# A change to a kernel

A Trainium2 kernel in raw Bass. Each change is traced through the code before it is run; then its result is given, and at the end why.

## The inputs

From the reference program:

~~~python
kernel_name = 'mk_xattn_ffn_d4_seqx_r8_6f6f52'
~~~

The reference program's inputs, by name, type and shape:

~~~text
x: float32 [4, 256, 256]
ctx_2048: float32 [4, 256, 256]
mask_BxSx4224_bf0: bool [4, 256, 528]
L0_xattn_Wq: float32 [256, 256]
L0_xattn_Wk: float32 [64, 256]
L0_xattn_Wv: float32 [64, 256]
L0_xattn_Wfc: float32 [256, 256]
L0_xattn_bfc: float32 [256]
L0_ffn_gate_w: float32 [256, 8]
L0_ffn_w1: float32 [8, 256, 128]
L0_ffn_b1: float32 [8, 128]
L0_ffn_w2: float32 [8, 128, 256]
L0_ffn_b2: float32 [8, 256]
L0_ffn_shared_w1: float32 [256, 256]
L0_ffn_shared_b1: float32 [256]
L0_ffn_shared_w2: float32 [256, 256]
L0_ffn_shared_b2: float32 [256]
L1_xattn_wq: float32 [256, 256]
L1_xattn_wk: float32 [256, 256]
L1_xattn_wv: float32 [256, 256]
L1_xattn_wo: float32 [256, 256]
L1_ffn_w1: float32 [1024, 256]
L1_ffn_w2: float32 [256, 1024]
L2_xattn_Wq: float32 [256, 256]
L2_xattn_Wk: float32 [256, 256]
L2_xattn_Wv: float32 [256, 256]
L2_ffn_W_fc: float32 [1024, 256]
L2_ffn_W_proj: float32 [256, 1024]
L3_xattn_Wq: float32 [256, 256]
L3_xattn_bq: float32 [256]
L3_xattn_Wkv: float32 [256, 512]
L3_xattn_bkv: float32 [512]
L3_xattn_Wp: float32 [256, 256]
L3_xattn_bp: float32 [256]
L3_ffn_router_w: float32 [256, 8]
L3_ffn_w1: float32 [8, 256, 1024]
L3_ffn_w2: float32 [8, 512, 256]
L3_ffn_w_gate: float32 [256, 1024]
L3_ffn_w_up: float32 [256, 1024]
L3_ffn_w_down: float32 [1024, 256]
~~~

## The kernel

This version passes the check below. Parts that the changes do not touch are left out, as marked.

~~~python
from contextlib import ExitStack
import numpy as np
import concourse.bass as bass
from concourse import mybir
F32 = mybir.dt.float32
BF16 = mybir.dt.bfloat16
U8, U16 = mybir.dt.uint8, mybir.dt.uint16
U32 = mybir.dt.uint32
I32 = mybir.dt.int32
ACT = mybir.ActivationFunctionType
ALU = mybir.AluOpType
AX = mybir.AxisListType
P = 128
BATCH, SEQ, D = 4, 256, 256
TOK = BATCH * SEQ
NT = TOK // P
NC = D // P
HALF = TOK // 2
PARTS = 3
MAGIC = 1.5 * 2.0 ** 23
LN_EPS = 1e-5
class Core:
    def __init__(self, nc, ctx):
        self.nc, self.ctx, self.serial, self.used, self.old = nc, ctx, 0, [], []
        self.X = self.sb(ctx, "X", [P, NT, D], F32)
        self.XN = self.sb(ctx, "XN", [P, NT, D], F32)
        self.XT = self.sb(ctx, "XT", [P, NC, TOK], F32)
        self.W2E = self.sb(ctx, "W2E", [P, 8, 4 * D], F32)
        both = self.W2E[:, :, :].rearrange("p e n -> p (e n)")
        self.CT = both[:, 0:NC * TOK].rearrange("p (c t) -> p c t", c=NC)
        self.W = [self.sb(ctx, "W0", [P, 5632], F32)[:, :], both[:, NC * TOK:NC * TOK + 5632]]
        self.identf = self.sb(ctx, "identf", [P, P], F32)
        self.identb = self.sb(ctx, "identb", [P, P], BF16)
        self.iota8 = self.sb(ctx, "iota8", [P, 8], F32)
        self.ln_eps = self.sb(ctx, "ln_eps", [P, 1], F32)
        self.magic = self.sb(ctx, "magic", [P, 2], F32)
        self.ST = self.sb(ctx, "ln_st", [P, NT, 6], F32)
        self.PS = ctx.enter_context(nc.psum_tensor("PS", [P, 8, 512], F32))
# ... lines 39 to 44 stand in the diff
    def sem(self, name):
        self.serial += 1
        handle = self.nc.alloc_semaphore(f"{name}_{self.serial}")
        self.used.append(handle)
        return handle
    def recycle(self):
        self.old, self.used = self.used, []
    def take_old(self):
        old, self.old = self.old, []
        return old
    def release(self, handles):
        for handle in handles:
            self.nc.release_semaphore(handle)
    def row_stats(self, dve, t):
        return dve.bn_stats(self.ST[:, t, :], self.X[:, t, :])
    def bank(self, b):
        return self.PS[:, b, :]
    def bank_bf16(self, b):
        return self.PS[:, b, :].bitcast(BF16)
class Chain:
    def __init__(self, eng, sem):
        self.eng, self.sem, self.n = eng, sem, 0
    def __call__(self, ins):
        self.n += 1
        ins.then_inc(self.sem, 1)
        self.eng.wait_ge(self.sem, self.n)
def setup(core, dram):
    nc = core.nc
    zeroed, made, iota_done = (core.sem(n) for n in ("zeroed", "made", "iota_done"))
    loaded = [core.sem(f"loaded{i}") for i in range(4)]
    with ExitStack() as ctx:
        iota_i = core.sb(ctx, "iota_i", [P, 8], I32)
        with nc.Block() as block:
            @block.sync
            def _(sp):
                for i in range(4):
                    sp.dma_start(core.X[:, 2 * i:2 * i + 2, :], dram["x"][2 * i * P:2 * (i + 1) * P, :].rearrange(
                        "(t p) d -> p t d", p=P)).then_inc(loaded[i], 16)
            @block.gpsimd
            def _(pool):
                pool.memset(core.identf[:, :], 0.0).then_inc(zeroed, 1)
                pool.wait_ge(zeroed, 1)
                pool.affine_select(out=core.identf[:, :], in_=core.identf[:, :], compare_op=ALU.not_equal,
                                   fill=1.0, base=0, pattern=[[-1, P]], channel_multiplier=1).then_inc(made, 1)
                pool.iota(iota_i[:, :], pattern=[[1, 8]], base=0, channel_multiplier=0).then_inc(iota_done, 1)
            @block.vector
            def _(dve):
                dve.wait_ge(made, 1)
                dve.tensor_copy(core.identb[:, :], core.identf[:, :])
                dve.wait_ge(iota_done, 1)
                dve.tensor_copy(core.iota8[:, :], iota_i[:, :])
                dve.memset(core.ln_eps[:, :], LN_EPS)
                for i in range(2):
                    dve.memset(core.magic[:, i:i + 1], (MAGIC, -MAGIC)[i])
                for t in range(NT):
                    dve.wait_ge(loaded[t // 2], 16)
                    core.row_stats(dve, t)
            @block.scalar
            def _(act):
                act.preload_act_table_set("sqrt_and_others")
def project_tokens(pe, core, src, Wm, C, first_bank, tiles):
    for t in tiles:
        b, o = first_bank + t // 2, (t % 2) * D
        for c in range(NC):
# ... lines 109 to 120 stand in the diff
        SD = core.sb(ctx, "ln_sd", [P, NT], F32)
        RS = core.sb(ctx, "ln_rs", [P, NT], F32)
        SH = core.sb(ctx, "ln_sh", [P, NT], F32)
        def features(half, c):
            return core.XT[:, c, half * HALF:(half + 1) * HALF], core.bank(2 * half + c)
# ... lines 126 to 141 stand in the diff
                    for th in range(2):
                        project_features(pe, core, core.CT, ahead_features, 0, th, 4 + th)
                for half in range(2):
                    for j in range(HN):
                        t = HN * half + j
                        pe.wait_ge(normed_a if t % 2 else normed_v, t // 2 + 1)
                        for c in range(NC):
                            ins = pe.transpose(core.PS[:, 2 * half + c, j * P:(j + 1) * P],
                                               core.XN[:, t, c * P:(c + 1) * P], core.identf[:, :])
                            if j == HN - 1:
                                ins.then_inc(transposed, 1)
                if ahead_features is not None:
                    for th in range(2):
                        project_features(pe, core, core.CT, ahead_features, 1, th, 6 + th)
            @block.scalar
            def _(act):
                for half in range(2):
                    T = slice(HN * half, HN * half + HN)
                    act.wait_ge(aggr, HN * (half + 1))
                    act.activation(SD[:, T], MV[:, T, 1], ACT.Sqrt, bias=core.ln_eps[:, 0:1]).then_inc(std, 1)
                    act.wait_ge(shift, half + 1)
                    for t in range(HN * half + 1, HN * half + HN, 2):
                        act.activation(core.XN[:, t, :], core.X[:, t, :], ACT.Identity, bias=SH[:, t:t + 1],
                                       scale=RS[:, t:t + 1]).then_inc(normed_a, 1)
                for half in range(2):
                    dst, src = features(half, 0)
                    act.wait_ge(transposed, 2 * half + 1)
                    act.activation(dst, src, ACT.Copy)
            @block.vector
            def _(dve):
                for half in range(2):
                    T = slice(HN * half, HN * half + HN)
                    for t in range(HN * half, HN * half + HN):
                        dve.bn_aggr(MV[:, t, :], core.ST[:, t, :]).then_inc(aggr, 1)
                    dve.wait_ge(std, half + 1)
                    dve.reciprocal(RS[:, T], SD[:, T]).then_inc(rstd, 1)
                    dve.wait_ge(rstd, half + 1)
                    dve.scalar_tensor_tensor(out=SH[:, T], in0=MV[:, T, 0], scalar=-1.0, in1=RS[:, T],
                                             op0=ALU.mult, op1=ALU.mult).then_inc(shift, 1)
                    for t in range(HN * half, HN * half + HN, 2):
                        dve.tensor_scalar(core.XN[:, t, :], core.X[:, t, :], MV[:, t, 0:1], RS[:, t:t + 1],
                                          ALU.subtract, ALU.mult).then_inc(normed_v, 1)
                for half in range(2):
                    dst, src = features(half, 1)
                    dve.wait_ge(transposed, 2 * half + 2)
                    dve.tensor_copy(dst, src)
    core.release(old)
def out_project(core, Wo, bias_dram):
    nc = core.nc
    start, transposed, evacuated, projected, loaded, biased, added = (core.sem(n) for n in (
        "start", "transposed", "evacuated", "projected", "loaded", "biased", "added"))
    with ExitStack() as ctx:
        BB = core.sb(ctx, "bias_all", [P, D], F32)
        with nc.Block() as block:
            @block.sync
            def _(sp):
                sp.dma_start(BB[:, :], bias_dram.partition_broadcast(P)).then_inc(loaded, 16)
# ... lines 199 to 225 left out
            def _(dve):
# ... lines 227 to 230 left out
                dve.wait_ge(loaded, 16)
# ... lines 232 to 246 left out
def attention_l0(core, Wq, Wk, Wv, VE, q8, k8, ones_dram, scale, prefetch):
# ... lines 248 to 257 left out
    shared = []
    for m in range(AHEAD):
        shared.append(("max", m))
        if m in (AHEAD - 9, AHEAD - 1):
            shared.append(("turn_max", (m + 1 - (AHEAD - 8)) // 8))
    after_step = {}
    for s in range(NS):
        events = [("max", 2 * s + AHEAD), ("max", 2 * s + AHEAD + 1)] if 2 * s + AHEAD < NM_ALL else []
        tail_events = []
        if s % 4 == 3 and (s + 5) // 4 < HALVES:
            tail_events.append(("turn_max", (s + 5) // 4))
        if s % STEPS in (2, 6) and s >= STEPS:
            tail_events.append(("turn", 2 * (s // STEPS - 1) + (s % STEPS == 6)))
        after_step[s] = tail_events
        shared += events + tail_events
    shared += [("turn", HALVES - 2), ("turn", HALVES - 1)]
    place_of = {event: n for n, event in enumerate(shared)}
# ... lines 275 to 284 left out
    with ExitStack() as ctx:
# ... lines 286 to 301 left out
        with nc.Block() as block:
            @block.sync
            def _(sp):
# ... lines 305 to 346 left out
                for n in range(HALVES):
                    load_max(n)
                    g = n // 2
                    if n % 2 and g >= 1:
                        if g + RING - 1 < GROUPS:
                            load(g + RING - 1)
                        for dst, src in prefetch[g - 1::GROUPS - 1]:
                            sp.dma_start(dst, src).then_inc(prefetched, 16)
                sp.wait_ge(prefetched, 16 * len(prefetch))
            @block.tensor
            def _(pe):
                def wait_shared(event):
                    n = place_of[event]
                    if n >= 3:
                        kind, i = shared[n - 3]
# ... lines 362 to 399 left out
                for u, (name, oc, m, th) in enumerate(units):
                    Wm, src = (Wk, core.CT) if name == "k" else (Wq, core.XT)
                    for c in range(NC):
                        ins = pe.matmul(core.PS[0:m, u, :], Wm[:, c, oc * P:oc * P + m],
                                        src[:, c, th * HALF:(th + 1) * HALF], start=(c == 0), stop=(c == NC - 1))
# ... lines 405 to 412 left out
                for kind, i in shared[:AHEAD + 2]:
# ... lines 414 to 507 left out
            def _(dve):
# ... lines 509 to 538 left out
                for kind, i in shared:
# ... lines 540 to 543 left out
def project_features(pe, core, src, Wm, oc, th, bank):
    for c in range(NC):
        ins = pe.matmul(core.bank(bank), Wm[:, c, oc * P:(oc + 1) * P], src[:, c, th * HALF:(th + 1) * HALF],
                        start=(c == 0), stop=(c == NC - 1))
    return ins
def attention_l2(core, Wq, Wv, q8, k8, block_mean, zeros, eps, scale, ffn_weights):
# ... lines 550 to 571 left out
    with ExitStack() as ctx:
# ... lines 573 to 599 left out
        with nc.Block() as block:
            @block.sync
            def _(sp):
                def store(T, dst, oc, i, last, stored):
                    sp.wait_ge((high, middle, low)[i], last + 1)
                    sp.dma_start(dst[32 * oc:32 * oc + 32, i], T[:, oc, i, :]).then_inc(stored, 16)
# ... lines 606 to 645 left out
            def _(pe):
# ... lines 647 to 672 left out
                for th in range(2):
                    project_features(pe, core, core.XT, Wq, 0, th, th).then_inc(q_projected, 1)
# ... lines 675 to 680 left out
                for th in range(2):
                    project_features(pe, core, core.XT, Wq, 1, th, 4 + th).then_inc(q_projected, 1)
# ... lines 683 to 685 left out
                project_tokens(pe, core, core.CT, Wv, D, 6, range(4)).then_inc(v_projected, 1)
                pe.wait_ge(scaled, NU)
                project_tokens(pe, core, core.CT, Wv, D, 2, range(4, NT)).then_inc(v_projected, 1)
                pe.wait_ge(logged, NU)
                pe.wait_ge(padded, 32)
                for s, (g, b, kt) in enumerate(steps):
                    if b == 0 and kt == 0:
                        pe.wait_ge(q_in[g % RING], 16 * PARTS * (g // RING + 1))
                        pe.wait_ge(k_in[g % RING], 16 * PARTS * (g // RING + 1))
                    if s >= 2:
                        pe.wait_ge(exped, s - 1)
                    keys = slice(b * SEQ + kt * P, b * SEQ + (kt + 1) * P)
                    q = Q[:, g % RING, :].rearrange("p (j t) -> p j t", t=TOK)
                    k = K[:, g % RING, :].rearrange("p (n t) -> p n t", t=TOK)
                    for j in range(PER):
                        ins = pe.matmul(core.PS[:, 2 * (s % 2) + j // 2, (j % 2) * SEQ:(j % 2 + 1) * SEQ],
                                        k[:, j, keys], q[:, j, b * SEQ:(b + 1) * SEQ], start=True, stop=True)
                    ins.then_inc(scored, 1)
                    if s == MIX_LAG:
                        pe.wait_ge(v_out, 2)
                        pe.wait_ge(zeroed, 1)
                    if s >= MIX_LAG:
                        mix(s - MIX_LAG)
                    if s >= 8 + LAG and (s - LAG) % 8 == 0:
                        turn((s - LAG) // 8 - 1)
                for s in range(NS - MIX_LAG, NS):
                    mix(s)
                turn(GROUPS - 1)
            @block.gpsimd
            def _(pool):
                pool.memset(EP[:, :], eps).then_inc(eps_set, 1)
                pool.memset(VE[:, :, :, :], 0.0).then_inc(cleared, 1)
                pool.wait_ge(cleared, 1)
                pool.memset(VE[:, :, :, 8], 1.0).then_inc(ones, 1)
                for u in range(NU):
                    pool.wait_ge(middle, u + 1)
                    pool.tensor_tensor(part(u, 2), R[:, u % 2, :], part(u, 1), ALU.subtract).then_inc(low, 1)
                def cast_weights(i):
                    if i == 0:
                        for stored in stored_k0:
# ... lines 726 to 731 stand in the diff
                def sign_weights(i):
                    pool.wait_ge(below, 4 * (i + 1))
                    pool.tensor_tensor(ABOVE, ABOVE, BELOW, ALU.subtract).then_inc(signed, 1)
                    if i:
                        pool.wait_ge(w_turned, 16 * i)
                def weight_signs(i):
                    pool.wait_ge(signed, i + 1)
                    pool.tensor_tensor(by_group(QW), by_group(ABOVE), SC[:, :].unsqueeze(2).to_broadcast([P, 32, GROUP]),
                                       ALU.mult).then_inc(weighted, 1)
                def widen(i):
                    pool.wait_ge(w_turned, 16 * (i + 1))
                    pool.tensor_copy(ffn_weights[i].rearrange("p a b -> p (a b)"), QWT)
                for g in range(GROUPS):
                    if g == 1:
                        cast_weights(0)
                    if g == 2:
                        sign_weights(0)
                        weight_signs(0)
                        cast_weights(1)
                    if g == 4:
                        widen(0)
                    if g == 5:
                        sign_weights(1)
                        weight_signs(1)
                    if g == 7:
                        widen(1)
                    for half in range(2):
                        piece = lambda T: T[:, 4 * half:4 * half + 4, PER * R8 * g:PER * R8 * (g + 1)]
                        pool.wait_ge(normed, 2 * g + half + 1)
                        pool.tensor_tensor(piece(core.X), piece(core.X), piece(core.XN), ALU.add).then_inc(x_added, 1)
            @block.scalar
            def _(act):
                def square(u):
                    name, oc, th = units[u]
                    if name == "q":
                        act.wait_ge(q_projected, 2 * oc + th + 1)
                    act.activation(SQ[:, u % 2, :], raw(u), ACT.Square).then_inc(squared, 1)
                act.preload_act_table_set("natural_log_exp_and_others")
                act.wait_ge(eps_set, 1)
# ... lines 771 to 998 left out
    BEFORE = core.sb(ctx, "before", [P, P], F32)
# ... lines 1000 to 1084 left out
def moe_silu(core, ctx, W1, WGU, WD, GW, xs, ys, out):
# ... lines 1086 to 1090 left out
    units = ([("shared", 0, t) for t in range(NT)] + [("block", None, b) for b in range(BLOCKS)]
             + [("shared", 1, t) for t in range(NT)])
# ... lines 1093 to 1103 left out
        core.sem(n) for n in ("scattered", "x_turned", "x_out", "up", "silued", "hidden", "h_turned", "h_out",
                              "down", "y_out", "merged"))
# ... lines 1106 to 1108 left out
    with nc.Block() as block:
# ... lines 1110 to 1139 left out
        def _(pe):
# ... lines 1141 to 1149 left out
            def go_up(u):
# ... lines 1151 to 1158 left out
                for side in range(2):
                    for c in range(NC):
                        if kind == "shared":
                            x = core.XT[:, c, i * P:(i + 1) * P]
                            w = WGU[:, side, c, half * HID:(half + 1) * HID]
# ... lines 1164 to 1177 left out
            def go_down(u):
# ... lines 1179 to 1182 left out
                for k in range(HC):
                    if kind == "shared":
                        w = WD[:, half * HC + k, :]
# ... lines 1186 to 1259 left out
def attention_l1(core, dram, Wq, Wk, Wv, Wo, xs, bv3, VI, SV):
    nc = core.nc
    scale = 1.0 / np.sqrt(D).item()
    with ExitStack() as ctx:
# ... lines 1264 to 1281 left out
        with nc.Block() as block:
            @block.sync
            def _(sp):
                sp.dma_start(VC[:, :, :], dram["ctx"].rearrange("(t p) d -> p t d", p=P)).then_inc(vc_in, 16)
                sp.wait_ge(vc_in, 16)
                for c in range(NC):
                    sp.wait_ge(v3_rounded, c + 1)
                    sp.dma_start_transpose(VI[:, :, c * P:(c + 1) * P], VQ[:, c, :]).then_inc(v3_turned, 16)
# ... lines 1290 to 1292 left out
            def _(pe):
                n = 0
                for Wm in (Wq, Wk):
# ... lines 1296 to 1323 left out
            def _(act):
# ... lines 1325 to 1327 left out
                for n, dst, src in copies():
                    if n % 2 == 0:
                        act.wait_ge(projected, n + 1)
                        act.activation(dst, src, ACT.Copy).then_inc(copied_a, 1)
# ... lines 1332 to 1342 left out
            def _(dve):
# ... lines 1344 to 1348 left out
                for n, dst, src in copies():
                    if n % 2 == 1:
                        dve.wait_ge(projected, n + 1)
                        dve.tensor_copy(dst, src).then_inc(copied_v, 1)
# ... lines 1353 to 1455 left out
def ffn_ternary(core, W1, W2):
# ... lines 1457 to 1459 left out
    with ExitStack() as ctx:
# ... lines 1461 to 1544 left out
        up, once, twice, weights, squared, squared_v, maxed, rooted, rounded, quant, turned, turned_out, down, added = (
            core.sem(n) for n in ("up", "once", "twice", "weights", "squared", "squared_v", "maxed", "rooted",
                                  "rounded", "quant", "turned",
                                  "turned_out", "down", "added"))
        with nc.Block() as block:
            @block.tensor
            def _(pe):
# ... lines 1552 to 1559 left out
                for t in range(NT + 1):
# ... lines 1561 to 1568 left out
                    if t >= 1:
                        u = t - 1
                        pe.wait_ge(turned_out, u + 1)
                        if u == 0:
                            pe.wait_ge(weights, 1)
# ... lines 1574 to 1605 left out
            def _(dve):
                chain = Chain(dve, core.sem("dve_chain"))
                ternary(dve, chain, 1, W2, T2).then_inc(weights, 1)
# ... lines 1609 to 1641 left out
def ffn_relu2(core, W1, W2, bk, k16, experts, spare):
# ... lines 1643 to 1662 left out
    with ExitStack() as ctx:
# ... lines 1664 to 1671 left out
        KR = spare[:, 0:2 * TOK].rearrange("p (t d) -> p t d", d=D)
        KP = core.sb(ctx, "l3_k_parts", [P, PARTS, NT, D], BF16)
        KT = [spare[:, 2 * TOK:3 * TOK].bitcast(BF16).rearrange("p (b n) -> p b n", n=P),
              core.sb(ctx, "l3_k_turned", [P, NT * NC, P], BF16)[:, :, :]]
        SK = core.sb(ctx, "l3_sk", [P, NT, HEADS], F32)
        IV = spare[:, 2 * TOK:2 * TOK + NT * HEADS].rearrange("p (t h) -> p t h", h=HEADS)
# ... lines 1678 to 1681 left out
        with nc.Block() as block:
            @block.sync
            def _(sp):
                for dst, src in experts[:SOON]:
                    sp.dma_start(dst, src).then_inc(core.experts_in, 16)
# ... lines 1687 to 1691 left out
                def store(i):
                    sp.wait_ge(k_turned[i], 16)
                    for c in range(NC):
                        sp.dma_start(k16[8 * c:8 * c + 8, 16 * i:16 * i + 16, :],
# ... lines 1696 to 1702 left out
                for dst, src in experts[SOON:]:
                    sp.dma_start(dst, src).then_inc(core.experts_in, 16)
# ... lines 1705 to 1789 left out
            def _(dve):
# ... lines 1791 to 1801 left out
                        dve.tensor_scalar(SK[:, :, :], SK[:, :, :], 1.0 / 127.0, 1e-8, ALU.mult, ALU.max).then_inc(k_scaled, 1)
                    elif n == 9:
                        dve.wait_ge(k_scaled, 1)
                        dve.reciprocal(IV[:, :, :], SK[:, :, :]).then_inc(k_inverse, 1)
                    elif n <= 13:
                        b = n - 10
                        dve.wait_ge(k_inverse, 1)
                        dve.tensor_tensor(heads(KB, b), heads(KB, b), of_heads(IV, b), ALU.mult).then_inc(k_ratio, 1)
                        dve.wait_ge(k_ratio, b + 1)
                        dve.tensor_scalar(pair(KB, b), pair(KB, b), MAGIC, -MAGIC, ALU.add, ALU.add).then_inc(k_whole, 1)
                        dve.wait_ge(k_whole, b + 1)
                        dve.tensor_tensor(heads(KB, b), heads(KB, b), of_heads(SK, b), ALU.mult).then_inc(k_back, 1)
                    if 12 <= n <= 15:
                        b = n - 12
                        dve.wait_ge(k_high, b + 1)
                        dve.tensor_tensor(pair(KR, b), pair(KB, b), pair(KP[:, 0], b), ALU.subtract).then_inc(k_rest, 1)
                    if 14 <= n <= 17:
                        b = n - 14
                        dve.wait_ge(k_middle, b + 1)
                        dve.tensor_tensor(pair(KP[:, 2], b), pair(KR, b), pair(KP[:, 1], b), ALU.subtract).then_inc(k_low, 1)
                for n, (th, k) in enumerate(units):
                    dve.wait_ge(relued, n + 1)
                    dve.tensor_tensor(H[:, th, k, :], R[:, n % 2, :], R[:, n % 2, :], ALU.mult).then_inc(squared, 1)
                    key_step(n)
                key_step(16)
                key_step(17)
                for th in range(2):
                    T = slice(4 * th, 4 * th + 4)
                    dve.wait_ge(meaned, th + 1)
                    dve.tensor_scalar(MS[:, T], core.PS[:, th, 0:4], 1.0 / HID, EPS, ALU.mult, ALU.add
                                      ).then_inc(eps_added, 1)
                    dve.wait_ge(rooted, th + 1)
                    dve.reciprocal(RS[:, T], RS[:, T]).then_inc(inverted, 1)
                    dve.wait_ge(inverted, th + 1)
                    for t in range(4 * th, 4 * th + 4):
                        dve.wait_ge(down, t + 1)
                        dve.scalar_tensor_tensor(out=core.X[:, t, :], in0=down_bank(t), scalar=RS[:, t:t + 1],
                                                 in1=core.X[:, t, :], op0=ALU.mult, op1=ALU.add).then_inc(added, 1)
                        if t:
                            dve.wait_ge(added, t)
# ... lines 1842 to 1848 stand in the diff
    LN255 = float(np.log(255.0))
    KB = TOK // P
    RING, SRING, ERING, TRING, CRING = 4, 3, 4, 5, 4
    CAST_LAG, LAG, QUICK = 6, 8, 2
    QS = 1.0 / 127.0
    units = [(h, t) for h in range(HEADS) for t in range(NT)]
    NU = len(units)
    by_pool = [True for u in range(NU)]
    cast_before = lambda u, pool: sum(1 for v in range(u) if by_pool[v] == pool)
    q_in = [core.sem(f"q_in{i}") for i in range(RING)]
    turned = [core.sem(f"turned{i}") for i in range(TRING)]
    projected, q_copied, q_maxed, q_scaled, q_inverse, q_ratio, q_whole, q_turned, out_a, out_v = (core.sem(n) for n in (
        "projected", "q_copied", "q_maxed", "q_scaled", "q_inverse", "q_ratio", "q_whole", "q_turned", "out_a", "out_v"))
    cleared, scored, maxed, biased, exped, cast_p, cast_v, mixed, inverted, normed = (core.sem(n) for n in (
        "cleared", "scored", "maxed", "biased", "exped", "cast_p", "cast_v", "mixed", "inverted", "normed"))
    with ExitStack() as ctx:
# ... lines 1865 to 1871 stand in the diff
        EP = core.sb(ctx, "l3_EP", [P, TRING, KB, P, 2], U8)
        ET = core.sb(ctx, "l3_ET", [P, CRING, KB, P], BF16)
        NM = core.sb(ctx, "l3_NM", [P, NU], F32)
        NB = core.sb(ctx, "l3_NB", [P, NU], F32)
        ZS = core.sb(ctx, "l3_ZS", [P, NU], F32)
        RZ = core.sb(ctx, "l3_RZ", [P, NU], F32)
        S = lambda u: core.PS[:, 2 * (u % SRING):2 * (u % SRING) + 2, :].rearrange("p b n -> p (b n)")
        half_of = lambda T, half: T[:, 4 * half:4 * half + 4, :]
        heads = lambda T, half: half_of(T, half).rearrange("p t (h d) -> p (t h) d", d=HD)
        of_heads = lambda T, half: T[:, 4 * half * HEADS:(4 * half + 4) * HEADS]
        scale_of = lambda h, t: SQS[:, t * HEADS + h:t * HEADS + h + 1]
        def wait_cast(eng, u):
            for pool, done in ((True, cast_p), (False, cast_v)):
                if cast_before(u + 1, pool):
                    eng.wait_ge(done, cast_before(u + 1, pool))
        def wait_turned(eng, m):
            eng.wait_ge(turned[m % TRING], 16 * (m // TRING + 1))
        with nc.Block() as block:
            @block.sync
            def _(sp):
                def load_k(h):
                    sp.dma_start(K[0:ROWS, h % RING, :], ks[h]).then_inc(q_in[h % RING], 16)
                def load_q(h):
                    for i in range(PARTS):
                        sp.dma_start(Q[HD * i:HD * (i + 1), h % RING, :], QT[HD * (h % 8):HD * (h % 8 + 1), h // 8, :]
                                     ).then_inc(q_in[h % RING], 16)
                def load(h):
                    sp.wait_ge(scored, NT * (h - RING + 1))
                    load_k(h)
                    load_q(h)
                sp.wait_ge(cleared, 2)
                for h in range(RING):
                    load_k(h)
                for dst, src in experts[:QUICK]:
                    sp.dma_start(dst, src).then_inc(core.experts_in, 16)
                sp.wait_ge(out_a, 2)
                for h in range(RING):
                    load_q(h)
                sp.wait_ge(out_v, 2)
                for m in range(NU // 2):
# ... lines 1912 to 1920 left out
                    if t == NT // 2 and QUICK + h < len(experts):
                        dst, src = experts[QUICK + h]
                        sp.dma_start(dst, src).then_inc(core.experts_in, 16)
                sp.wait_ge(core.experts_in, all_experts)
# ... lines 1925 to 1937 left out
            def _(pe):
                for half in range(2):
                    project_tokens(pe, core, core.XT, Wq, D, 0, range(4 * half, 4 * half + 4)).then_inc(projected, 1)
                for half in range(2):
                    pe.wait_ge(q_whole, half + 1)
                    for c in range(NC):
                        for j in range(4):
                            ins = pe.transpose(core.bank_bf16(4 + 2 * half + c)[:, j * P:(j + 1) * P],
                                               QI[:, 4 * half + j, c * P:(c + 1) * P], core.identb[:, :])
# ... lines 1947 to 1949 left out
                for i in range(WARM):
                    pe.matmul(core.bank(7), core.identb[:, :], VI[:, 0:2, :].rearrange("p t d -> p (t d)"),
                              start=True, stop=True)
                for n in range(NU + LAG):
# ... lines 1954 to 1963 left out
                    if n >= LAG:
# ... lines 1965 to 1969 left out
                        for k in range(KB):
                            ins = pe.matmul(core.PS[:, 6 + h % 2, t * HD:(t + 1) * HD], ET[:, u % CRING, k, :],
                                            VI[:, k, h * HD:(h + 1) * HD], start=(k == 0), stop=(k == KB - 1))
# ... lines 1973 to 1988 left out
            def _(dve):
                for half in range(2):
                    dve.wait_ge(projected, half + 1)
                    dve.tensor_tensor(half_of(QF, half), core.PS[:, 2 * half:2 * half + 2, :].rearrange(
                        "p b (u d) -> p (b u) d", d=D), bq.unsqueeze(1).to_broadcast([P, 4, D]), ALU.add).then_inc(q_copied, 1)
                    dve.wait_ge(q_copied, half + 1)
                    dve.tensor_reduce(of_heads(SQS, half), heads(QF, half), axis=AX.X, op=ALU.max,
                                      apply_absolute_value=True).then_inc(q_maxed, 1)
                    dve.wait_ge(q_maxed, half + 1)
                    dve.tensor_scalar(of_heads(SQS, half), of_heads(SQS, half), QS, 1e-8 * HD ** 0.5, ALU.mult, ALU.max
                                      ).then_inc(q_scaled, 1)
                    dve.wait_ge(q_scaled, half + 1)
                    dve.reciprocal(of_heads(IQ, half), of_heads(SQS, half)).then_inc(q_inverse, 1)
                    dve.wait_ge(q_inverse, half + 1)
                    dve.tensor_scalar(of_heads(SQS, half), of_heads(SQS, half), HD ** -0.5, None, ALU.mult)
# ... lines 2004 to 2006 left out
                    dve.tensor_scalar(half_of(QI, half), half_of(QF, half), MAGIC, -MAGIC, ALU.add, ALU.add
# ... lines 2008 to 2018 left out
                        dve.tensor_scalar(NB[:, n:n + 1], NM[:, n:n + 1], scale_of(h, t), LN255,
                                          ALU.mult, ALU.add).then_inc(biased, 1)
                    u = n - CAST_LAG
                    if 0 <= u < NU and not by_pool[u]:
                        cast(dve, u).then_inc(cast_v, 1)
                    u = n - LAG - 1
                    if u >= 0 and u % NT == NT - 1:
                        h = u // NT
                        dve.wait_ge(mixed, u + 1)
                        dve.reciprocal(RZ[:, h * NT:(h + 1) * NT], ZS[:, h * NT:(h + 1) * NT]).then_inc(inverted, 1)
                        dve.wait_ge(inverted, h + 1)
                        dve.tensor_tensor(core.XN[:, :, h * HD:(h + 1) * HD],
                                          core.PS[:, 6 + h % 2, 0:NT * HD].rearrange("p (t d) -> p t d", d=HD),
                                          RZ[:, h * NT:(h + 1) * NT].unsqueeze(2).to_broadcast([P, NT, HD]),
                                          ALU.mult).then_inc(normed, 1)
def layers_kernel(nc, dram, scratch, out):
    with ExitStack() as ctx:
        core = Core(nc, ctx)
        slot = [0]
        def place(specs):
            W = core.W[slot[0] % 2]
            slot[0] += 1
            at, views, loads = 0, {}, []
            for name, src in specs:
                if src.shape[0] % P == 0:
                    c, n = src.shape[0] // P, src.shape[1]
                    v = W[:, at:at + c * n].rearrange("p (c n) -> p c n", c=c)
                    loads.append((v, src.rearrange("(c p) n -> p c n", p=P)))
                    at += c * n
                else:
                    r, n = src.shape
                    v = W[0:r, at:at + n]
                    loads.append((v, src))
                    at += n
                views[name] = v
            assert at <= (5632 if slot[0] % 2 == 0 else 4352), at
            return views, loads
        kept = core.W[0][:, 4352:5632]
        Wk3, Wv3 = (kept[:, 2 * D * i:2 * D * (i + 1)].rearrange("p (c n) -> p c n", c=NC) for i in range(2))
        bk3, bv3 = kept[:, 4 * D:5 * D], core.sb(ctx, "L3bv", [P, NC], F32)[:, :]
# ... lines 2059 to 2065 stand in the diff
            w2 = core.sb(c0, "L0w2", [P, 10, D], F32)
            b1 = core.sb(c0, "L0b1", [P, 10], F32)
            b2 = core.sb(c0, "L0b2", [10, D], F32)
            for e in range(8):
                loads.append((w1[:, :, e * P:(e + 1) * P], dram["L0w1"][e].rearrange("(c p) n -> p c n", p=P)))
            loads.append((w1[:, :, 8 * P:10 * P], dram["L0sw1"].rearrange("(c p) n -> p c n", p=P)))
            loads.append((w2[:, 0:8, :], dram["L0w2"].rearrange("e p n -> p e n")))
            loads.append((w2[:, 8:10, :], dram["L0sw2"].rearrange("(e p) n -> p e n", p=P)))
            loads.append((b1[:, 0:8], dram["L0b1T"]))
            loads.append((b1[:, 8:10], dram["L0sb1T"]))
            loads.append((b2[0:8, :], dram["L0b2"]))
            loads.append((b2[8:9, :], dram["L0sb2"]))
            loads.append((b2[9:10, :], dram["zero_row"]))
            loads.append((Wv3, dram["L3Wv"].rearrange("(c p) n -> p c n", p=P)))
            loads.append((Wk3, dram["L3Wk"].rearrange("(c p) n -> p c n", p=P)))
            loads.append((bk3, dram["L3bk"]))
            loads.append((bv3, dram["L3bvT"]))
            with ExitStack() as c1:
                VE = core.sb(c1, "L0VE", [P, NT, 8, 32], F32)
                attention_l0(core, w["L0WqT"], w["L0WkT"], w["L0WvT"], VE, scratch["q0"], scratch["k0"],
                             dram["ones"], 8 ** -0.5, loads)
            out_project(core, w["L0WfcT"], dram["L0bfc"])
            core.recycle()
            w = w_next
            w_next, loads = place([(n, dram[n]) for n in ("L1wqT", "L1wkT", "L1wvT", "L1woT")])
            layer_norm(core, loads)
            moe_gelu(core, c0, w1, w2, b1, b2, w["L0gate"])
        core.recycle()
        w = w_next
        w_next, loads = place([(n, dram[n]) for n in ("L1w1T", "L1w2T")])
        VI = core.sb(ctx, "L3VI", [P, NT, D], BF16)
        SV = core.sb(ctx, "L3SV", [P, NC], F32)
        layer_norm(core, loads, ahead_features=Wv3)
        attention_l1(core, dram, w["L1wqT"], w["L1wkT"], w["L1wvT"], w["L1woT"], scratch["xs"], bv3, VI[:, :, :],
                     SV[:, :])
        core.recycle()
        w = w_next
        w_next, loads = place([(n, dram[n]) for n in ("L2WqT", "L2WkT", "L2WvT")])
        layer_norm(core, loads)
        ffn_ternary(core, w["L1w1T"], w["L1w2T"])
        core.recycle()
        w = w_next
        w_next, loads = place([(n, dram[n]) for n in ("L2W1", "L2W2")])
        layer_norm(core, loads, ahead_features=w["L2WkT"])
        attention_l2(core, w["L2WqT"], w["L2WvT"], scratch["q2"], scratch["k2"], dram["block_mean"], dram["zero_rows"],
# ... lines 2111 to 2141 stand in the diff
        @block.vector
        def _(dve):
            for c in range(NC):
                dve.tensor_scalar(Wm[:, c, :], Wm[:, c, :], SV[:, c:c + 1], None, ALU.mult)
def kernel(**inputs):
    import ml_dtypes
    import concourse.bacc as bacc
    from concourse.bass_utils import run_bass_kernel_spmd
    nc = bacc.Bacc("TRN2", target_bir_lowering=False, num_devices=1)
    a = {k: np.asarray(v) for k, v in inputs.items()}
    wkv = np.concatenate([a["L2_xattn_Wk"], a["L2_xattn_Wv"]], 0)
    l3kv, l3b = a["L3_xattn_Wkv"], a["L3_xattn_bkv"]
    by_group = np.arange(D).reshape(8, 4, 8).transpose(0, 2, 1).ravel()
    feature = np.arange(P)
    block_mean = ((feature[:, None] // 32 == feature // 32) & (feature[:, None] % 4 == feature % 4)) / 8
    arrays = {
        "block_mean": block_mean.astype(np.float32), "zero_rows": np.zeros((24, 12 * TOK), ml_dtypes.bfloat16),
        "ones": np.ones((PARTS, 4 * TOK), ml_dtypes.bfloat16),
        "x": a["x"].reshape(TOK, D), "ctx": a["ctx_2048"].reshape(TOK, D), "ctxT": a["ctx_2048"].reshape(TOK, D).T,
        "L0WqT": a["L0_xattn_Wq"][by_group].T, "L0WkT": a["L0_xattn_Wk"].T, "L0WvT": a["L0_xattn_Wv"].T,
        "L0WfcT": a["L0_xattn_Wfc"].T, "L0bfc": a["L0_xattn_bfc"],
        "L0gate": a["L0_ffn_gate_w"], "L0w1": a["L0_ffn_w1"], "L0b1T": a["L0_ffn_b1"].T, "L0w2": a["L0_ffn_w2"],
        "L0b2": a["L0_ffn_b2"], "L0sw1": a["L0_ffn_shared_w1"], "L0sb1T": a["L0_ffn_shared_b1"].reshape(2, P).T,
        "L0sw2": a["L0_ffn_shared_w2"], "L0sb2": a["L0_ffn_shared_b2"].reshape(1, D),
        "zero_row": np.zeros((1, D), np.float32),
        "L1wqT": a["L1_xattn_wq"].T, "L1wkT": a["L1_xattn_wk"].T, "L1wvT": a["L1_xattn_wv"].T,
        "L1woT": a["L1_xattn_wo"].T, "L1w1T": a["L1_ffn_w1"].T, "L1w2T": a["L1_ffn_w2"].T,
        "L2WqT": a["L2_xattn_Wq"][by_group].T, "L2WkT": wkv[0::2][by_group].T, "L2WvT": wkv[1::2].T,
        "L2W1": a["L2_ffn_W_fc"], "L2W2": a["L2_ffn_W_proj"],
        "L3Wq": a["L3_xattn_Wq"], "L3Wk": l3kv[:, :D], "L3Wv": l3kv[:, D:], "L3Wp": a["L3_xattn_Wp"],
        "L3bq": np.broadcast_to(a["L3_xattn_bq"], (P, D)), "L3bk": np.broadcast_to(l3b[:D], (P, D)),
        "L3bvT": l3b[D:].reshape(NC, P).T, "L3bp": a["L3_xattn_bp"],
        "L3router": a["L3_ffn_router_w"], "L3w1": a["L3_ffn_w1"], "L3w2": a["L3_ffn_w2"],
        "L3wg": a["L3_ffn_w_gate"], "L3wu": a["L3_ffn_w_up"], "L3wd": a["L3_ffn_w_down"],
    }
    arrays = {k: np.ascontiguousarray(v) for k, v in arrays.items()}
    dram = {k: nc.dram_tensor(k, v.shape, mybir.dt.from_np(v.dtype), kind="ExternalInput").ap()
            for k, v in arrays.items()}
    scratch = {n: nc.dram_tensor(n, s, BF16, kind="Internal").ap() for n, s in (
        ("q2", (64, PARTS, 4, TOK)), ("k2", (64, PARTS, 4, TOK)), ("q0", (64, PARTS, 4, TOK)), ("k0", (64, PARTS, TOK)),
        ("k16", (16, 48, TOK)))}
    for n in ("xs", "ys"):
        scratch[n] = nc.dram_tensor(n, (2 * TOK + 7 * P, D), F32, kind="Internal").ap()
    out = nc.dram_tensor("out", (TOK, D), F32, kind="ExternalOutput").ap()
    layers_kernel(nc, dram, scratch, out)
    r = run_bass_kernel_spmd(nc, [arrays], core_ids=[0])
    return r.results[0]["out"].reshape(BATCH, SEQ, D)
~~~

## The check

Each version is built for the chip and then run in the instruction-level simulator with its race detector on. The run must end, and the outputs must be finite and agree with the reference within bounds. A version can fail by a data race, a semaphore race, a deadlock, NaN or inf, wrong values, a read of memory that it has not written, or a refusal by the build. The simulator fills memory that was never written with NaN and refuses most reads of bytes that still belong to an earlier tile.

## Change 1, to the kernel above

~~~diff
--- before.py
+++ after.py
@@ -39,6 +39,7 @@
         self.out_stored = nc.alloc_semaphore("out_stored")
         self.xs_cleared = nc.alloc_semaphore("xs_cleared")
         self.experts_in = nc.alloc_semaphore("experts_in")
+        self.weights_in, self.weights_sent = nc.alloc_semaphore("weights_in"), 0
     def sb(self, ctx, name, shape, dt):
         self.serial += 1
         return ctx.enter_context(self.nc.sbuf_tensor(f"sb_{name}_{self.serial}", shape, dt))
@@ -109,12 +110,13 @@
             ins = pe.matmul(core.PS[:, b, o:o + C], src[:, c, t * P:(t + 1) * P], Wm[:, c, :],
                             start=(c == 0), stop=(c == NC - 1))
     return ins
-def layer_norm(core, weights, ahead=None, ahead_features=None):
+def layer_norm(core, weights, ahead=None, ahead_features=None, at_once=False):
     nc = core.nc
     HN = NT // 2
     old = core.take_old()
-    aggr, std, rstd, shift, transposed, loaded = (core.sem(n) for n in (
-        "aggr", "std", "rstd", "shift", "transposed", "loaded"))
+    aggr, std, rstd, shift, transposed = (core.sem(n) for n in ("aggr", "std", "rstd", "shift", "transposed"))
+    sent_by_now = core.weights_sent
+    core.weights_sent += 16 * len(weights)
     normed_a, normed_v = core.sem("normed_a"), core.sem("normed_v")
     with ExitStack() as ctx:
         MV = core.sb(ctx, "ln_mv", [P, NT, 2], F32)
@@ -126,16 +128,20 @@
         with nc.Block() as block:
             @block.sync
             def _(sp):
+                if sent_by_now:
+                    sp.wait_ge(core.weights_in, sent_by_now)
                 for dst, src in weights:
-                    sp.dma_start(dst, src).then_inc(loaded, 16)
-                if weights:
-                    sp.wait_ge(loaded, 16 * len(weights))
+                    sp.dma_start(dst, src).then_inc(core.weights_in, 16)
+                if at_once:
+                    sp.wait_ge(core.weights_in, core.weights_sent)
             @block.gpsimd
             def _(pool):
                 for handle in old:
                     pool.sem_clear(handle)
             @block.tensor
             def _(pe):
+                if sent_by_now and (ahead is not None or ahead_features is not None):
+                    pe.wait_ge(core.weights_in, sent_by_now)
                 if ahead is not None:
                     project_tokens(pe, core, core.CT, ahead, ahead.shape[2], 4, range(0, NT))
                 if ahead_features is not None:
@@ -726,6 +732,7 @@
                             pool.wait_ge(stored, 16)
                         pool.wait_ge(stored_q0, 16 * PARTS)
                         pool.wait_ge(stored_1, 16 * 2 * PARTS)
+                        pool.wait_ge(core.weights_in, core.weights_sent)
                     else:
                         pool.wait_ge(below, 4 * i)
                     pool.tensor_copy(WB, ffn_weights[i].rearrange("p a b -> p (a b)")).then_inc(cast, 1)
@@ -1842,7 +1849,7 @@
                             core.row_stats(dve, t - 1)
                 dve.wait_ge(added, NT)
                 core.row_stats(dve, NT - 1)
-def attention_l3(core, Wq, bq, ks, VI, SQS, experts, all_experts):
+def attention_l3(core, Wq, bq, ks, VI, SQS, experts, all_experts, spare):
     nc = core.nc
     HEADS, HD = 16, 16
     ROWS, WARM = 48, 12
@@ -1865,7 +1872,7 @@
         Q = core.sb(ctx, "l3_Q", [P, RING, TOK], BF16)
         K = core.sb(ctx, "l3_K", [P, RING, TOK], BF16)
         QF = core.XN
-        QI = core.sb(ctx, "l3_qi", [P, NT, D], BF16)
+        QI = spare.bitcast(BF16).rearrange("p (t d) -> p t d", d=D)
         QT = core.sb(ctx, "l3_qt", [P, NC, TOK], BF16)
         IQ = core.sb(ctx, "l3_iq", [P, NT * HEADS], F32)
         E = core.sb(ctx, "l3_E", [P, ERING, TOK, 2], U8)
@@ -2059,7 +2066,7 @@
         w, loads = place([(n, dram[n]) for n in ("L0WqT", "L0WkT", "L0WvT", "L0WfcT")])
         setup(core, dram)
         loads.append((core.CT, dram["ctxT"].rearrange("(c p) t -> p c t", p=P)))
-        layer_norm(core, loads)
+        layer_norm(core, loads, at_once=True)
         w_next, loads = place([("L0gate", dram["L0gate"])])
         with ExitStack() as c0:
             w1 = core.sb(c0, "L0w1", [P, NC, 10 * P], F32)
@@ -2111,31 +2118,34 @@
                      1e-6, 8 ** -0.5, (w_next["L2W1"], w_next["L2W2"]))
         core.recycle()
         w = w_next
-        w_next, loads = place([(n, dram[n]) for n in ("L3Wq", "L3Wp", "L3bq")])
+        w_next, loads = place([(n, dram[n]) for n in ("L3Wq", "L3bq")])
+        w_next["L3Wp"] = Wv3
+        loads.append((Wv3, dram["L3Wp"].rearrange("(c p) n -> p c n", p=P)))
         layer_norm(core, loads, ahead=Wk3)
         W1 = core.sb(ctx, "L3w1", [P, 8, NC * 2 * 512], F32)
         first_half = [(W1[:, e, c * 4 * D:(c + 1) * 4 * D], dram["L3w1"][e, c * P:(c + 1) * P, :])
                       for e in range(8) for c in range(NC)]
         second_half = [(core.W2E[:, e, :].rearrange("p (c n) -> p c n", n=D), dram["L3w2"][e].rearrange(
             "(c p) n -> p c n", p=P)) for e in range(8)]
-        ffn_relu2(core, w["L2W1"], w["L2W2"], bk3, scratch["k16"], first_half, core.W[0][:, 5 * D:4352])
+        ffn_relu2(core, w["L2W1"], w["L2W2"], bk3, scratch["k16"], first_half, core.W[0][:, 3 * D:3 * D + 3 * TOK])
         core.recycle()
         w = w_next
         layer_norm(core, [])
+        router = core.sb(ctx, "L3router", [P, NC, 8], F32)
+        WD = core.sb(ctx, "L3wd", [P, 8, D], F32)
+        WGU = core.W[0][:, 0:4 * TOK].rearrange("p (s c n) -> p s c n", s=2, c=NC)
+        shared = [(router[:, :, :], dram["L3router"].rearrange("(c p) n -> p c n", p=P)),
+                  (WGU[:, 0], dram["L3wg"].rearrange("(c p) n -> p c n", p=P)),
+                  (WGU[:, 1], dram["L3wu"].rearrange("(c p) n -> p c n", p=P)),
+                  (WD[:, :, :], dram["L3wd"].rearrange("(c p) n -> p c n", p=P))]
         with ExitStack() as c4:
             SQS = core.sb(c4, "L3SQS", [P, NT * 16], F32)
-            attention_l3(core, w["L3Wq"], w["L3bq"][:, 0, :], scratch["k16"], VI, SQS[:, :], second_half,
-                         16 * len(first_half + second_half))
+            attention_l3(core, w["L3Wq"], w["L3bq"][:, 0, :], scratch["k16"], VI, SQS[:, :], second_half + shared,
+                         16 * len(first_half + second_half + shared), core.W[0][:, 3 * D:3 * D + TOK])
             scale_rows(core, w["L3Wp"], SV)
         out_project(core, w["L3Wp"], dram["L3bp"])
         core.recycle()
-        router = core.sb(ctx, "L3router", [P, NC, 8], F32)
-        WD = core.sb(ctx, "L3wd", [P, 8, D], F32)
-        WGU = core.W[0][:, 0:4 * TOK].rearrange("p (s c n) -> p s c n", s=2, c=NC)
-        layer_norm(core, [(router[:, :, :], dram["L3router"].rearrange("(c p) n -> p c n", p=P)),
-                          (WGU[:, 0], dram["L3wg"].rearrange("(c p) n -> p c n", p=P)),
-                          (WGU[:, 1], dram["L3wu"].rearrange("(c p) n -> p c n", p=P)),
-                          (WD[:, :, :], dram["L3wd"].rearrange("(c p) n -> p c n", p=P))])
+        layer_norm(core, [])
         moe_silu(core, ctx, W1, WGU, WD, router, scratch["xs"], scratch["ys"], out)
 def scale_rows(core, Wm, SV):
     with core.nc.Block() as block:
~~~

### Trace

1. The diff, hunk by hunk:
- `Core` gains `weights_in`, never recycled, and the build-time count `weights_sent`.
- `layer_norm` drops `loaded` and its closing wait. It waits for earlier batches before sending its own, closes a batch only under `at_once`, and adds a PE wait before the ahead projections.
- `attention_l2`: `cast_weights(0)` gains a Pool wait.
- `attention_l3`: `QI` becomes a bf16 view of `spare`, and a parameter is added.
- The first `layer_norm` gets `at_once=True`.
- `L3Wp` moves into `Wv3`, the `ffn_relu2` spare starts at 3*D, and router, `WD` and `WGU` loads move into `attention_l3`'s experts list. The last `layer_norm` loads nothing.

2. Semaphore values. The batches are:
- First: L0 with CT, 5 loads, value 80.
- L1 projections: 4 loads, 144.
- L1 ffn: 2, 176.
- L2 projections: 3, 224.
- L2 ffn: 2, 256.
- L3: `L3Wq`, `L3bq`, `L3Wp`, 3, 304.

The last two calls pass an empty list and wait for 304. Can a partial increment of a later batch meet an earlier wait? SP runs `sp.wait_ge(core.weights_in, sent_by_now)` before the first new `dma_start`, so a later increment exists only after the full earlier sum. The Trainium skill (DMA page) says the full increment means all data has landed, and warns about two DMAs sharing a semaphore at intermediate counts; only complete sums are waited for here. PE's wait for the same value is equally unambiguous. No `sem_clear` touches this handle, because it is outside `used`.

3. Who reads each batch, and after which wait?
- L0 weights and CT: `at_once` gives SP a wait for 80, and the block ends after it.
- `L0gate`, `Wv3`, `Wk3`, `bk3`: prefetched in `attention_l0`, closed by `sp.wait_ge(prefetched, 16 * len(prefetch))`.
- L1 projections, sent before `moe_gelu`: the next `layer_norm` has SP wait for 144, before `attention_l1`.
- L1 ffn, sent before `attention_l1`: SP waits for 176 in the norm before `ffn_ternary`.
- `L2WkT` is read inside the next norm by `project_features`. Its PE stream opens with `pe.wait_ge(core.weights_in, sent_by_now)`, value 224. The early read is ordered.
- L3 batch: waited for at 304 in the norm before `attention_l3`.

4. The one batch read in the phase directly after its send is L2 ffn, through `ffn_weights` in `attention_l2`. The printed readers and writers are Pool's `tensor_copy(WB, ffn_weights[i]...)` and `widen`. The added `pool.wait_ge(core.weights_in, core.weights_sent)` is 256 and comes under `i == 0`. Pool issues `cast_weights(0)` at g=1, `cast_weights(1)` at g=2 and `widen(0)` at g=4, all behind it in one stream. Both arrays are included in 256. Act and DVE code of this phase is partly left out; the printed flow works from `WB` onward.

5. Could a late DMA land on scratch of the phase it now overlaps? The loads formerly finished before that phase and the weights had to survive it, so a phase writing those bytes would have destroyed them. The new placement of the L3 batch is the exception and needs sums. `L3Wq` takes W0 columns 0..511, `L3bq` (128 rows, c=1) 512..767, so `at`=768=3*D, below 4352. `ffn_relu2` spare is 768..3839, length 3072=3*TOK. `KR` uses 768..2815, `KT[0]` 2816..3839. `Wk3` is 4352..4863, `Wv3` 4864..5375, `bk3` 5376..5631. All are disjoint.

6. `Wv3` overwritten by `L3Wp`: its last printed reader is the norm with `ahead_features=Wv3`, before `attention_l1`, which does not receive `Wv3`. The overwrite is sent three norms later. PE's concurrent `ahead=Wk3` reads other columns. `scale_rows` and `out_project` receive a [P, NC, D] view as before, holding 256 rows as c=2.

7. `QI`: spare is W0 columns 768..1791, 1024 fp32 words = 2048 bf16 = NT*D. It is written by DVE and read by PE transposes, SBUF bf16 on both sides as formerly. No weight load is pending there, since SP waited for 304 one block earlier.

8. `WGU` covers W0 0..4095, over `L3Wq`, `L3bq` and `QI`. When are the loads sent? experts has 8+4=12 entries. Entries 0 and 1 go early; entry 2+h goes at `t == NT // 2`. Router is index 8, h=6. `WGU[:, 0]` is 9, h=7; `WGU[:, 1]` 10, h=8; `WD` 11, h=9. Heads run to 15, so all are sent. SP passed `out_a` 2 and `out_v` 2 before the loop. Those are evacuations of the turned q, which follow PE's transposes of `QI`, which follow `q_whole`, which follows `projected` and the bq add. The exact increment lines are omitted, but the subsequent `load_q` already depends on that completed result. The overwrite is therefore behind every reader. `Wv3` begins at 4864, above 4095.

9. Count: `all_experts` is 16*(16+8+4)=448, and the issued loads are 16 in `ffn_relu2` plus 12 here. `sp.wait_ge(core.experts_in, all_experts)` closes the router, `WGU` and `WD` loads before `moe_silu`, so the emptied last norm loses nothing.

10. Space in `attention_l3`, bytes per partition:
- X, XN, XT 24576; W2E 32768; W0 22528; identities and small core tiles 1004; L3bv, VI, SV 4112. Sum 84988.
- W1 65536 gives 150524. Router 64 and WD 8192 give 158780. SQS 512 gives 159292.
- Q 8192, K 8192, QT 4096, IQ 512, E 8192, EP 10240, ET 8192, four statistics 2048: 49664.

Total 208956 against about 208 KiB. That leaves about 3,900 bytes, and rounding of the few small tiles is far below it. The net growth is 8256-4096=4160, and it fits.

11. Router and WD are allocated after the preceding norm's block and `ffn_relu2`'s stack have closed, and written only from h=6 on. Their bytes are not reused inside the scope. Removed waits were only `loaded`; each consumer has a replacement in steps 3, 4 and 9. A deadlock needs a wait for something unsent: every target equals the sum of batches already sent by SP earlier in program order.

12. Weighing: no fault is established. The riskiest new access is the `WGU[:, 0]` load over `L3Wq`, `L3bq` and `QI` during `attention_l3`, closed by `sp.wait_ge(out_v, 2)` with its `out_a` partner. Second is the early read of `ffn_weights`, closed by the Pool wait for 256, with some omitted lines as residual risk. The forecast is a pass.

Verdict before the run: it passes the check (chance of passing: 86 in 100).

### Result

The version passed the check.

## Why change 1 passed

A near version failed with a semaphore race:

~~~text
SemaphoreRace: SP (I-3242) waits for semaphore $103 weights_in >= 144, which can be met by SP (I-2501) (incremented it to 96), SP (I-2502) (incremented it to 112), SP (I-2503) (incremented it to 128), SP (I-2504) (incremented it to 144) and also by SP (I-2503) (incremented it to 128), SP (I-2504) (incremented it to 144), SP (I-3139) (incremented it to 160), SP (I-3140) (incremented it to 176): on hardware the wait may pass after either.
~~~

From that version to this one:

~~~diff
--- before.py
+++ after.py
@@ -129,9 +129,10 @@
             @block.sync
             def _(sp):
+                if sent_by_now:
+                    sp.wait_ge(core.weights_in, sent_by_now)
                 for dst, src in weights:
                     sp.dma_start(dst, src).then_inc(core.weights_in, 16)
-                needed = core.weights_sent if at_once else sent_by_now
-                if needed:
-                    sp.wait_ge(core.weights_in, needed)
+                if at_once:
+                    sp.wait_ge(core.weights_in, core.weights_sent)
             @block.gpsimd
             def _(pool):
@@ -140,4 +141,6 @@
             @block.tensor
             def _(pe):
+                if sent_by_now and (ahead is not None or ahead_features is not None):
+                    pe.wait_ge(core.weights_in, sent_by_now)
                 if ahead is not None:
                     project_tokens(pe, core, core.CT, ahead, ahead.shape[2], 4, range(0, NT))
~~~

`weights_in` is shared by every weight batch that `layer_norm` sends and never cleared, so a wait for an earlier total is safe only if no later increment can help meet it. In `layer_norm`, SP now runs `sp.wait_ge(core.weights_in, sent_by_now)` ahead of the loop of `dma_start`. When the two loads of the third batch are sent, 144 has already been reached.

The near version sent the batch first and then waited for `needed`. Its message shows this: SP's wait for 144 could be met by I-2501 to I-2504 (96 to 144), or with help from I-3139 and I-3140 (160 and 176). DMAs complete out of order, so the total does not say which loads landed. The message gives the rule for the wait. The Trainium skill's DMA page gives the hazard of two in-flight DMAs on one semaphore.

The same order covers PE's wait before `ahead_features=w["L2WkT"]`: 224 is complete before SP sends more. The near version had no PE wait there, so that read was likely unordered (not run).

The one batch left open and read in the very next phase, the two `ffn_weights` arrays, is closed by Pool's wait for `core.weights_sent`, 256 at that point. The first batch is closed by `at_once`.

On a chip. No chip run of this version is shown, and a pass in the simulator leaves that open.

The trace in hindsight. The forecast was right. Step 2 decided it: later increments exist only behind SP's wait for the earlier sum, exactly what the near version lacked. The totals 80, 144, 176, 224, 256 and 304, the 448 of `experts_in` and the 208956 bytes recount correctly.
Step 4 is false in "The one batch read in the phase directly after its send is L2 ffn": the first batch is also read directly afterwards, in `attention_l0`, closed by `at_once=True`, as step 3 had said.
Step 8 inferred what `out_a` and `out_v` mean from left-out increment lines, and step 4 rested partly on left-out Act and DVE code. The pass settles both for the simulator's race detector, and the build settles the space sum of step 10.

To carry over. When a semaphore becomes a running total shared by successive DMA batches, check that the next batch's increments are ordered after each wait for an earlier total or after the increments which that wait counts, for example by a wait of the issuing queue for the full earlier total, and that every engine reading a batch early has its own wait or, as with `at_once`, comes behind a wait that closes the batch before the block ends.
